# A change to a kernel

A Trainium2 kernel in raw Bass. Each change is traced through the code before it is run; then its result is given, and at the end why.

## The inputs

The reference program's inputs, by name, type and shape:

~~~text
x: float32 [1250, 1024]
src: int32 [21250]
dst: int32 [21250]
edge_weight: float32 [21250]
L0_gnn_bias: float32 [1024]
L1_gnn_rms_w: float32 [1024]
L1_gnn_W_down: float32 [1024, 256]
L1_gnn_Wl: float32 [256, 256]
L1_gnn_Wr: float32 [256, 256]
L1_gnn_att: float32 [4, 64]
L1_gnn_W_up: float32 [256, 1024]
L2_gnn_W: float32 [1024, 1024]
L2_gnn_b: float32 [1024]
L3_gnn_W_self0: float32 [1024, 1024]
L3_gnn_W_neigh0: float32 [1024, 1024]
L3_gnn_b0: float32 [1024]
L3_gnn_W_self1: float32 [1024, 1024]
L3_gnn_W_neigh1: float32 [1024, 1024]
L3_gnn_b1: float32 [1024]
~~~

## The kernel

This version passes the check below. Parts that the changes do not touch are left out, as marked.

~~~python
from contextlib import ExitStack
import concourse.bass as bass
from concourse import mybir
DT = mybir.dt
F32, F32R, I32 = DT.float32, DT.float32r, DT.int32
ALU = mybir.AluOpType
ACT = mybir.ActivationFunctionType
AX = mybir.AxisListType
P = 128
NODES, EDGES = 1250, 21250
FEAT, HID, HEADS = 1024, 256, 4
HEAD_DIM = HID // HEADS
BLOCKS = -(-NODES // P)
ROWS = BLOCKS * P
KB = FEAT // P
HALF = 512
PART = P // 2
QUAD = HALF // P
PAIR = 2 * P
SUB = 53
SUBS = -(-NODES // SUB)
# ... lines 22 to 28 left out
CELL = 11
CELL_VIEW = 2 * P
CELL_COLS = CELL * BLOCKS
BATCH = 4
BATCHES = -(-NODES // (CELL * BATCH))
CELLS = BATCH * BATCHES
WEIGHT_BATCHES = -(-FEAT // (CELL * BATCH))
CELL_ROUNDS = -(-P * ROW_EDGES // CELL_VIEW)
FIELDS = 3
KH = HID // P
QUADS = SUB_TILES // QUAD
FAR_EDGE = 32768.0
NO_NODE = 4 * ROWS
# ... lines 42 to 46 left out
class Memory:
    def __init__(self, nc, ctx, stage):
        self.nc, self.ctx, self.stage, self.named, self.gathered = nc, ctx, stage, [], []
    def sb(self, name, shape, dtype=F32, side=None):
        return self.ctx.enter_context(self.nc.sbuf_tensor(f"{self.stage}_{name}", shape, dtype, side=side))
# ... lines 52 to 61 left out
    def clear(self):
# ... lines 63 to 67 left out
        for first, last in zip([n for n in numbers if n - 1 not in numbers], ends):
            self.nc.gpsimd.sem_clear(range(first, last + 1))
        self.nc.all_engine_barrier(sem_only=True)
def setup(nc, io, g, edge_fields):
    with ExitStack() as ctx:
        m = Memory(nc, ctx, "setup")
        iota_i = m.sb("iota_i", [P, ROWS], I32)
# ... lines 75 to 80 left out
        att = m.sb("att", [P, KH])
# ... lines 82 to 109 left out
        def _(pool):
            pool.iota(iota_i[:, :], pattern=[[1, ROWS]], base=0, channel_multiplier=0).then_inc(made, 1)
            pool.iota(row_i[:, :], pattern=[[0, 1]], base=0, channel_multiplier=1).then_inc(made, 1)
            pool.iota(node_i[:, :], pattern=[[SUB, SUBS]], base=0, channel_multiplier=1).then_inc(made, 1)
# ... lines 114 to 123 left out
        def _(act):
            act.wait_ge(one_ready, 1)
            for part in range(2):
                nc.scalar.activation(g["counts_t"][:, part * BLOCKS // 2:(part + 1) * BLOCKS // 2, :],
                                     g["one"][:, :].unsqueeze(2).to_broadcast([P, BLOCKS // 2, ROWS]), ACT.Copy,
                                     scale=0.0)
            for part in range(2):
                clear_weights(nc, g, part)
        @block.vector
        def _(dve):
# ... lines 134 to 145 left out
            nc.vector.tensor_copy(sub_nodes[:, 0, :],
                                  iota_i[:, 0:SUB * SUBS].rearrange("p (b n) -> p b n", n=SUB)[:, :, 0])
            dve.drain()
            nc.vector.tensor_scalar(cell_nodes[:, 1, :], cell_nodes[:, 0, :], float(CELL - 1), None, ALU.add)
            nc.vector.tensor_scalar(sub_nodes[:, 1, :], sub_nodes[:, 0, :], float(SUB - 1), None, ALU.add)
# ... lines 151 to 158 left out
            def find(nodes, hit, count):
                wide = [P, count, ROW_GROUPS]
                nc.vector.tensor_tensor(hit[:, 0], nodes[:, 1, :].unsqueeze(2).to_broadcast(wide),
                                        spans[:, 0, :].unsqueeze(1).to_broadcast(wide), ALU.is_ge)
                nc.vector.tensor_tensor(hit[:, 1], nodes[:, 0, :].unsqueeze(2).to_broadcast(wide),
# ... lines 164 to 194 left out
            nc.vector.tensor_scalar(lower[:, :], row[:, :], float(PART), -float(PART), ALU.is_ge, ALU.mult)
            nc.vector.tensor_scalar(g["part_sign"][:, 0:1], row[:, :], float(PART), -1.0, ALU.is_lt, ALU.mult)
            nc.vector.tensor_scalar(g["part_sign"][:, 1:2], row[:, :], float(PART), -1.0, ALU.is_ge, ALU.mult)
            nc.vector.tensor_scalar(g["pick"][:, :, :],
                                    g["iota"][:, 0:QUADS * HEADS].unsqueeze(2).to_broadcast([P, QUADS * HEADS, PART]),
# ... lines 200 to 204 left out
            nc.vector.tensor_scalar(held_row[:, 1:2], held_row[:, 0:1], float(SUB), None, ALU.is_lt)
# ... lines 206 to 210 left out
            for h in range(HEADS):
                k, r = h // 2, h % 2 * PART
                nc.vector.tensor_copy(g["att_rows"][r:r + PART, k, HEADS + h:HEADS + h + 1], att[r:r + PART, k:k + 1])
# ... lines 214 to 245 left out
def gather_fields(nc, g, edge_fields, landed):
    nc.gpsimd.indirect_dma_start(g["fields"][:, :, :].rearrange("g e f -> g (e f)"), None,
                                 edge_fields.rearrange("(r n) f -> r (n f)", n=GROUP),
                                 bass.IndirectOffsetOnAxis(g["cell_row"][0:CELLS, :], 0)).then_inc(landed, 16)
def clear_weights(nc, g, part):
    span = slice(part * WEIGHT_BATCHES // 2, (part + 1) * WEIGHT_BATCHES // 2)
    return nc.scalar.activation(g["weights_held"][0:CELL_COLS, span, :],
# ... lines 253 to 256 left out
def build_graph(nc, g, edge_fields, wt_d, w_hi, w_lo, xt_first, xt_d):
# ... lines 258 to 262 left out
    with nc.Fori(0, rounds), ExitStack() as ctx:
        m = Memory(nc, ctx, "build")
        fields = g["fields"]
        key, part, weight = (fields[:, :, n].bitcast(F32) for n in range(FIELDS))
# ... lines 267 to 324 left out
        def _(dve):
# ... lines 326 to 333 left out
            nc.vector.tensor_copy(part, fields[:, :, 1]).then_inc(part_made, 1)
            dve.wait_ge(fields_turned, 4)
            for n, held in enumerate((edge_key, edge_src)):
                nc.vector.tensor_copy(held[:, :, :].rearrange("p g t -> p t g"),
# ... lines 338 to 340 left out
            def make_hot(b):
                s, tiles = b % 2, slice(b * BATCH, (b + 1) * BATCH)
                for hot, held, width, ready in ((src_hot[s], edge_src, P, src_ready),
# ... lines 344 to 350 left out
                    nc.vector.tensor_tensor(
                        hot[:, :, :], g["iota"][:, 0:width].unsqueeze(1).to_broadcast(wide),
                        held[:, tiles, :].rearrange("p g t -> p (g t)").unsqueeze(2).to_broadcast(wide),
                        ALU.is_equal).then_inc(ready, 1)
            def add_counts(b):
                nodes = slice(b * BATCH * CELL, (b + 1) * BATCH * CELL)
                held = g["counts_t"][:, :, nodes]
                dve.wait_ge(counted, b + 1)
                nc.vector.tensor_tensor(held, count_ps[b % 2][:, :].rearrange("p (n a) -> p a n", a=BLOCKS),
                                        held.bitcast(F32), ALU.add).then_inc(added, 1)
            def add_weights(b):
                held = g["weights_held"][0:CELL_COLS, b, :]
                dve.wait_ge(cells_done, b + 1)
                nc.vector.tensor_tensor(held, weight_ps[b % 2][:, :], held, ALU.add).then_inc(weight_out, 1)
# ... lines 365 to 411 left out
        def _(pe):
            for n, (held, made) in enumerate(((key, key_made), (part, part_made))):
                pe.wait_ge(made, 1)
                for t in range(2):
                    nc.tensor.transpose(turn_ps[0][:, (2 * n + t) * CELLS:(2 * n + t + 1) * CELLS],
                                        held[:, t * P:(t + 1) * P], g["ident"][0:CELLS, 0:CELLS])\
# ... lines 418 to 468 left out
def picked(g, first, end):
    return g["pick"][:, first:end, :].rearrange("p x n -> p (x n)")
def rows(dram, tile):
    return dram[bass.ds(tile * P, P), :]
class WeightSplit:
    def __init__(self, m, name, dram, width, blocks=KB, scale=None):
        self.dram, self.width, self.blocks, self.scale = dram, width, blocks, scale
# ... lines 476 to 482 left out
    def load(self, sp):
        for k in range(self.blocks):
            if k >= self.slots:
                sp.wait_ge(self.raw_free, k - self.slots + 1)
            sp.dma_start(self.raw[:, k % self.slots, :], self.dram[k * P:(k + 1) * P, :])\
# ... lines 488 to 512 left out
    return last
class Norm:
    def __init__(self, m):
        self.stats = m.sb("ln_stats", [P, 2, 6])
        self.mean_var = m.sb("ln_mean_var", [P, 2])
        self.rstd = m.sb("ln_rstd", [P, 1])
        self.var_ready, self.std_ready = m.sem("ln_var_ready"), m.sem("ln_std_ready")
    def root(self, act, nc, g, n):
        act.wait_ge(self.var_ready, n)
        nc.scalar.activation(self.rstd[:, :], self.mean_var[:, 1:2], ACT.Sqrt, bias=g["eps"][:, :])\
            .then_inc(self.std_ready, 1)
    def program(self, dve, nc, out, x, n):
        for h in range(2):
            nc.vector.bn_stats(self.stats[:, h, :], x[:, h * HALF:(h + 1) * HALF])
        dve.drain()
        nc.vector.bn_aggr(self.mean_var[:, :], self.stats[:, :, :]).then_inc(self.var_ready, 1)
        dve.wait_ge(self.std_ready, n)
        nc.vector.reciprocal(self.rstd[:, :], self.rstd[:, :])
        dve.drain()
        return nc.vector.tensor_scalar(out, x, self.mean_var[:, 0:1], self.rstd[:, :], ALU.subtract,
# ... lines 533 to 539 stand in the diff
        w = WeightSplit(m, "down", io["L1_gnn_W_down"], HID, scale=rms_w)
        left = WeightSplit(m, "left", io["L1_gnn_Wl"], HID, blocks=KH)
        right = WeightSplit(m, "right", io["L1_gnn_Wr"], HID, blocks=KH)
        bias = m.sb("bias", [P, FEAT])
        x = m.sb("x", [P, 2, FEAT])
        y = m.sb("y", [P, 2, FEAT])
        xt_hi = [m.sb(f"xt_hi{u}", [P, KB, P], F32R) for u in range(2)]
        xt_lo = [m.sb(f"xt_lo{u}", [P, KB, P], F32R) for u in range(2)]
        xt = [xt_first, m.sb("xt1", [P, KB, P])]
        yt_hi = m.sb("yt_hi", [P, KB, P], F32R)
        yt_lo = m.sb("yt_lo", [P, KB, P], F32R)
        square = m.sb("square", [P, FEAT])
        rms = m.sb("rms", [P, 2, 2])
        down = m.sb("down", [P, HID])
        xl = m.sb("xl", [P, 2, HID])
        xr = [m.sb(f"xr_{part}", [P, 2, HID], F32R) for part in ("hi", "lo")]
        att_row = m.sb("att_row", [P, HID])
        loop_sum = m.sb("loop_sum", [P, HID])
        loop_score = m.sb("loop_score", [P, 2, HEADS])
        dt_hi = m.sb("dt_hi", [P, KH, P], F32R)
        dt_lo = m.sb("dt_lo", [P, KH, P], F32R)
        norm = Norm(m)
        y_ps = m.ps("y_ps", [P, FEAT])
        yt_ps = m.ps("yt_ps", [P, KB * P])
        down_ps = m.ps("down_ps", [P, HID])
        dt_ps = m.ps("dt_ps", [P, HID])
        xl_ps = m.ps("xl_ps", [P, HID])
        xr_ps = m.ps("xr_ps", [P, HID])
        names = "rms_ready bias_ready w_lo_ready xt_hi_ready xt_lo_ready multiplied y_ps_free bias_added normed turned " \
                "squared yt_hi_ready yt_lo_ready down_whole down_ready down_turned dt_hi_ready dt_lo_ready " \
                "xl_whole xl_ready xr_hi_ready xr_lo_ready xr_ready xr_whole att_ready best_clear first_loaded last_scored"
        s = {n: m.sem(n) for n in names.split()}
        x_ready, xt_ready, y_stored = m.sems("x_ready"), m.sems("xt_ready"), m.sems("y_stored")
# ... lines 573 to 591 stand in the diff
        def messages_stored(engine, tiles):
            for u in range(2):
                engine.wait_ge(xl_stored[u], 16 * ((tiles + 1 - u) // 2))
        def scores_stored(engine, tiles):
            for u in range(2):
                engine.wait_ge(xr_stored[u], 48 * ((tiles + 1 - u) // 2))
        @block.sync
        def _(sp):
            def load_turned(tile):
                u = tile % 2
                if tile >= 2:
                    sp.wait_ge(s["xt_lo_ready"], tile - 1)
                sp.dma_start(xt[u][:, :, :].rearrange("p b n -> p (b n)"), rows(io["x_t"], tile))\
                    .then_inc(xt_ready[u], 16)
            def load_plain(tile):
                u = tile % 2
                if tile >= 2:
                    sp.wait_ge(s["y_ps_free"], tile - 1)
                sp.dma_start(x[:, u, :], rows(io["x"], tile)).then_inc(x_ready[u], 16)
            def store_normed(tile):
# ... lines 612 to 614 left out
            def store_heads(tile):
                u = tile % 2
                sp.wait_ge(s["xl_ready"], tile + 1)
                sp.dma_start(rows(xl_d, tile), xl[:, u, :]).then_inc(xl_stored[u], 16)
                sp.wait_ge(s["xr_lo_ready"], tile + 1)
                for d, part in zip(xr_d, xr):
                    sp.dma_start(rows(d, tile), part[:, u, :].bitcast(F32)).then_inc(xr_stored[u], 16)
                sp.wait_ge(s["xr_whole"], tile + 1)
                if tile < BLOCKS - 1:
                    sp.dma_start(rows(loop_d, tile), loop_score[:, u, :]).then_inc(xr_stored[u], 16)
# ... lines 625 to 636 left out
            window = bass.ds(first_edge, WINDOW)
# ... lines 638 to 640 left out
            for tile in range(BLOCKS):
# ... lines 642 to 644 left out
                if tile == EARLY + 2:
# ... lines 646 to 648 left out
                    own_messages(sp, 0, EARLY * P // SUB, range(HEADS))
                    own_scores(sp, 0, EARLY * P // SUB)
# ... lines 651 to 656 left out
            own_messages(sp, EARLY * P // SUB, SUBS, range(HEADS // 2))
            scores_stored(sp, BLOCKS - 1)
            sp.wait_ge(xr_stored[(BLOCKS - 1) % 2], 48 * (BLOCKS // 2) - 16)
            sp.wait_ge(s["last_scored"], 2 * 16 * (SUBS - LAST_ROW // SUB))
# ... lines 661 to 664 left out
        def _(pe):
            def multiply(tile, half):
                u = tile % 2
                passes = [(part, k) for part in range(3) for k in range(KB)]
                for n in range(half * len(passes) // 2, (half + 1) * len(passes) // 2):
                    part, k = passes[n]
# ... lines 671 to 673 left out
                    if part == 1 and k == 0:
                        pe.wait_ge(s["xt_lo_ready"], tile + 1)
                    if part == 2 and tile == 0:
                        pe.wait_ge(s["w_lo_ready"], k + 1)
                    held, weight = ((xt_hi, w_hi), (xt_lo, w_hi), (xt_hi, w_lo))[part]
                    for a in range(0, FEAT, HALF):
                        last = nc.tensor.matmul(y_ps[:, a:a + HALF], held[u][:, k, :], weight[:, k, a:a + HALF],
# ... lines 681 to 691 left out
            def multiply_turned(tile):
                pe.wait_ge(s["yt_lo_ready"], tile + 1)
                pe.wait_ge(s["down_ready"], tile)
                product(nc, down_ps, yt_hi, yt_lo, w, width=HID).then_inc(s["down_whole"], 1)
            def turn_down(tile):
                pe.wait_ge(s["down_ready"], tile + 1)
                pe.wait_ge(s["dt_lo_ready"], tile)
                for k in range(KH):
# ... lines 700 to 702 left out
            def multiply_down(tile):
                pe.wait_ge(s["dt_lo_ready"], tile + 1)
                pe.wait_ge(s["xr_ready"], tile)
                product(nc, xl_ps, dt_hi, dt_lo, left, width=HID)
                product(nc, xr_ps, dt_hi, dt_lo, right, width=HID).then_inc(s["xl_whole"], 1)
# ... lines 708 to 724 left out
        def _(act):
# ... lines 726 to 754 left out
            def take_heads(tile):
# ... lines 756 to 759 left out
                nc.scalar.activation(xr[0][:, u, :], xr_ps[:, :], ACT.Copy).then_inc(s["xr_hi_ready"], 1)
# ... lines 761 to 785 left out
            own_scores(act, EARLY * P // SUB, LAST_ROW // SUB)
            own_scores(act, LAST_ROW // SUB, LAST_ROW // SUB + 1, LAST_ROW % SUB)
# ... lines 788 to 790 left out
            own_messages(act, EARLY * P // SUB, SUBS, range(HEADS // 2, HEADS))
        @block.vector
        def _(dve):
# ... lines 794 to 804 left out
            def finish(tile):
                u = tile % 2
                dve.wait_ge(s["bias_added"], tile + 1)
                if tile >= 2:
                    dve.wait_ge(y_stored[u], 16 * (tile // 2))
                    dve.wait_ge(s["squared"], tile - 1)
                    dve.wait_ge(s["turned"], tile - 1)
                dve.wait_ge(s["multiplied"], tile + 1)
                nc.vector.tensor_tensor(y[:, u, :], y_ps[:, :], x[:, u, :], ALU.add).then_inc(s["y_ps_free"], 1)
                dve.drain()
                norm.program(dve, nc, y[:, u, :], y[:, u, :], tile + 1).then_inc(s["normed"], 1)
# ... lines 816 to 835 left out
            def take_heads(tile):
                u = tile % 2
                dve.wait_ge(s["xr_hi_ready"], tile + 1)
                nc.vector.tensor_tensor(xr[1][:, u, :], xr_ps[:, :], xr[0][:, u, :].bitcast(F32), ALU.subtract)\
                    .then_inc(s["xr_lo_ready"], 1)
                dve.wait_ge(s["xl_ready"], tile + 1)
                nc.vector.tensor_tensor(loop_sum[:, :], xr_ps[:, :], xl[:, u, :], ALU.add)\
                    .then_inc(s["xr_ready"], 1)
# ... lines 844 to 849 left out
                nc.vector.tensor_reduce(loop_score[:, u, :].rearrange("p (t k) -> p k t", t=2),
                                        loop_sum[:, :].rearrange("p (k t d) -> p k t d", k=KH, t=2),
# ... lines 852 to 859 left out
            for tile in range(BLOCKS + 2):
                if tile < BLOCKS:
                    finish(tile)
# ... lines 863 to 881 left out
                if tile == CLEAR:
                    nc.vector.memset(best[:, :, :], 0.0)
                    nc.vector.memset(summed[:, :, :, :], 1.0).then_inc(s["best_clear"], 1)
def attention_stage(nc, g, src_d, dst_d, xl_d, xr_d, best, summed, x1_d, mixed_d, fetched, first_src, dst_wide):
    UNITS = QUADS * KH
    LAST = SUBS * UNITS
# ... lines 888 to 890 left out
    AHEAD_VISIT, AHEAD_NEEDS = 17, -(-len(fetched.mixed) * P // SUB)
    rounds = nc.values_load(g["rounds"][0:1, 1:2], min_val=1, max_val=ROUNDS)
    with nc.Fori(0, rounds) as again, ExitStack() as ctx:
# ... lines 894 to 898 left out
        xr = slots("xr", [P, HID], F32R, 3)
        got = slots("got", [P, SUB_TILES, HID], F32, 3)
# ... lines 901 to 906 left out
        unit_max = slots("unit_max", [P, QUADS, KH])
        new_best = slots("new_best", [P, KH], F32R)
        fall = slots("fall", [P, KH])
        shift = slots("shift", [P, P + 2 * HEADS], F32R)
        shifted_rows = m.sb("shifted_rows", [P, HALF])
        clamped = m.sb("clamped", [P, QUAD, QUADS * HEADS])
        keep = slots("keep", [SUB, HEADS])
        hot = slots("hot", [P, SUB_TILES + 1, SUB])
        weighted = slots("weighted", [P, SUB_TILES, HEADS, HEAD_DIM + 1])
        inverse = m.sb("inverse", [SUB, HEADS])
        mixed = slots("mixed", [SUB, HID])
        nothing = m.sb("nothing", [ROWS - SUB * SUBS, HEAD_DIM])
# ... lines 919 to 923 left out
        src_ready, dst_ready, xr_ready, raw_ready = (
            m.sems(f"{n}_ready", k) for n, k in (("src", 3), ("dst", 3), ("xr", 3), ("raw", RAWS)))
# ... lines 926 to 933 left out
            m.sem(n) for n in
            "fall_ready shift_ready shifted shifted_out turned clamp_ready exp_ready keep_ready hot_ready".split())
        weighed, mixed_in, out_ready = (m.sem(n) for n in "weighed mixed_in out_ready".split())
        mixed_stored = m.sems("mixed_stored")
        block = m.block(gpsimd_works=True)
        @block.sync
        def _(sp):
            def load(j):
                base = sp.value_load(g["edge_first"][0:1, j:j + 1], min_val=0, max_val=P * ROW_EDGES - GROUP)
                edge = sp.snap(base + again * WINDOW, min_val=0, max_val=EDGES_HELD - WINDOW)
                window = bass.ds(edge, WINDOW)
                if j >= 3:
                    sp.wait_ge(got_ready[j % 3][QUADS - 1], 16 * QUAD * (j // 3))
                if j >= 1:
                    sp.dma_start(src[j % 3][:, :], src_d[window].rearrange("(p t) -> p t", p=P))\
                        .then_inc(src_ready[j % 3], 16)
                    sp.wait_ge(far_ready, j)
                    sp.dma_start(dst_wide[:, :], dst_d[window].partition_broadcast(P)).then_inc(dst_wide_ready, 16)
                if j >= 3:
# ... lines 953 to 961 stand in the diff
                    .then_inc(dst_ready[j % 3], 16)
            def fetch(k):
                if k >= RAWS:
                    sp.wait_ge(w_low_ready, k - RAWS + 1)
                sp.dma_start(fetched.raw[k % RAWS][:, :], fetched.rows[k]).then_inc(raw_ready[k % RAWS], 16)
            def load_next():
                base = sp.value_load(g["edge_first"][0:1, 0:1], min_val=0, max_val=P * ROW_EDGES - GROUP)
                edge = sp.snap(base + again * WINDOW + WINDOW, min_val=0, max_val=EDGES_HELD - WINDOW)
                window = bass.ds(edge, WINDOW)
                last = SUBS - 1 - (SUBS - 1) % 3
                sp.wait_ge(got_ready[0][QUADS - 1], 16 * QUAD * (last // 3 + 1))
                sp.dma_start(src[0][:, :], src_d[window].rearrange("(p t) -> p t", p=P)).then_inc(next_loaded, 16)
                sp.wait_ge(far_ready, SUBS)
                sp.dma_start(dst_wide[:, :], dst_d[window].partition_broadcast(P)).then_inc(next_loaded, 16)
            def load_ahead():
                for t, tile in enumerate(fetched.x):
                    sp.dma_start(tile[:, :], rows(x1_d, t)).then_inc(ahead_loaded, 16)
                for b in range(2):
                    sp.wait_ge(mixed_stored[b], 16 * ((AHEAD_NEEDS + 1 - b) // 2))
                for t, tile in enumerate(fetched.mixed):
                    sp.dma_start(tile[:, :], rows(mixed_d, t)).then_inc(ahead_loaded, 16)
            def store(j):
                sp.wait_ge(out_ready, j + 1)
                sp.dma_start(mixed_d[j * SUB:(j + 1) * SUB, :], mixed[j % 2][:, :])\
# ... lines 986 to 990 left out
            for h in range(HEADS):
                sp.dma_start(mixed_d[SUB * SUBS:ROWS, h * HEAD_DIM:(h + 1) * HEAD_DIM], nothing[:, :])\
# ... lines 993 to 1006 left out
            sp.wait_ge(nothing_stored, 16 * HEADS)
# ... lines 1008 to 1013 left out
        def _(pool):
            for j in range(SUBS):
# ... lines 1016 to 1018 left out
                for t in range(SUB_TILES):
# ... lines 1020 to 1023 left out
                    pool.indirect_dma_start(got[s][:, t, :], None, xl_d,
                                            bass.IndirectOffsetOnAxis(src[s][:, t:t + 1], 0))\
                        .then_inc(got_ready[s][t // QUAD], 16)
        @block.tensor
        def _(pe):
            def messages(i):
                j, a, k, b = i // UNITS, i % UNITS // KH, i % KH, i % 2
# ... lines 1031 to 1033 left out
                if i % UNITS == 0:
                    pe.wait_ge(xr_ready[s], 32 * (j // 3 + 1))
# ... lines 1036 to 1044 left out
                nc.tensor.matmul(message_ps[b][:, :], xr[s][:, k * P:(k + 1) * P],
                                 hot_t[s][:, a * HALF:(a + 1) * HALF], start=False, stop=True,
                                 skip_group_check=True).then_inc(message_ready, 1)
            def score(i):
                j, a, k = i // UNITS, i % UNITS // KH, i % KH
# ... lines 1050 to 1052 left out
                nc.tensor.matmul(row_ps[j % 2][:, :], g["att_rows"][:, k, (1 - a) * HEADS:(1 - a) * HEADS + P],
# ... lines 1054 to 1063 left out
            def take_shift(j):
                pe.wait_ge(shift_ready, j + 1)
                for a in range(QUADS):
                    last = nc.tensor.matmul(row_ps[j % 2][:, :], shift[j % 2][:, (1 - a) * HEADS:(1 - a) * HEADS + P],
# ... lines 1068 to 1077 left out
            def mix(j, tiles):
                for t in tiles:
# ... lines 1080 to 1083 left out
                    last = nc.tensor.matmul(mix_ps[j % 2][0:2 * SUB, 0:HEADS * (HEAD_DIM + 1)],
# ... lines 1085 to 1122 left out
        def _(act):
# ... lines 1124 to 1149 left out
            def keep_sums(j):
# ... lines 1151 to 1154 left out
                held = keep[b][:, :].rearrange("p (k t) -> p t k", t=2)
                for part in range(2):
                    last = nc.scalar.activation(held[:, part, :], fall[b][part * PART:part * PART + SUB, :], ACT.Exp)
                last.then_inc(keep_ready, 1)
            def take_shifted(j):
                act.wait_ge(shifted, j + 1)
                if j >= 1:
                    act.wait_ge(turned, j)
                nc.scalar.activation(shifted_rows[:, :], row_ps[j % 2][:, :], ACT.Copy).then_inc(shifted_out, 1)
            def exponentials(j):
                act.wait_ge(clamp_ready, j + 1)
                if j >= 2:
                    act.wait_ge(mixed_in, j - 1)
                nc.scalar.activation(
                    weighted[j % 2][:, :, :, HEAD_DIM].rearrange("p (a t) h -> p t a h", t=QUAD),
                    clamped[:, :, :].rearrange("p t (a h) -> p t a h", a=QUADS), ACT.Exp).then_inc(exp_ready, 1)
            def high(k):
                act.wait_ge(raw_ready[k % RAWS], 16 * (k // RAWS + 1))
                nc.scalar.activation(fetched.hi[k], fetched.raw[k % RAWS][:, :], ACT.Copy).then_inc(w_high_ready, 1)
            find_nodes(0)
            for i in range(LAST + 2 * UNITS):
                j, q = i // UNITS, i % UNITS
                if q == 0 and 2 <= j <= SUBS + 1:
                    exponentials(j - 2)
                if i < LAST:
                    scale(i)
                if q == 1 and 1 <= j <= SUBS:
                    take_rows(j - 1)
# ... lines 1183 to 1190 stand in the diff
        def _(dve):
            def clear(s):
                nc.vector.memset(xr[s][:, :].bitcast(F32), 0.0).then_inc(cleared, 1)
            def bend(i):
                dve.wait_ge(scaled_ready, i + 1)
                if i >= 3:
                    dve.wait_ge(scored, i - 2)
                nc.vector.tensor_tensor(bent[i % 3][:, :], message_ps[i % 2][:, :], scaled[i % 2][:, :], ALU.max)\
                    .then_inc(bent_ready, 1)
            def take_max(j, u):
                a, k = u // KH, u % KH
                dve.wait_ge(spread_out, j * UNITS + u + 1)
                if u == 0:
                    dve.wait_ge(far_ready, j + 1)
                nc.vector.tensor_tensor_reduce(apart[u][:, :], spread_ps[u % 2][:, :],
                                               far[j % 3][:, a * HALF:(a + 1) * HALF], 1.0, best[:, j, k:k + 1],
                                               ALU.subtract, ALU.max, unit_max[j % 2][:, a, k:k + 1])\
                    .then_inc(maxed, 1)
            def take_best(j):
# ... lines 1210 to 1217 left out
                nc.vector.tensor_tensor(shift[b][:, HEADS:2 * HEADS].rearrange("p (k t) -> p k t", t=2),
                                        now.unsqueeze(2).to_broadcast([P, KH, 2]),
                                        g["part_sign"][:, :].unsqueeze(1).to_broadcast([P, KH, 2]), ALU.mult)\
                    .then_inc(shift_ready, 1)
                nc.vector.tensor_tensor(fall[b][:, :], best[:, j, :], now, ALU.subtract).then_inc(fall_ready, 1)
            def keep_best(j):
                dve.wait_ge(fall_ready, j + 1)
                nc.vector.tensor_copy(best[:, j, :], new_best[j % 2][:, :].bitcast(F32))
            def find_edges(j):
                dve.wait_ge(dst_ready[j % 3], 16 * (j // 3 + 1))
                if j >= 2:
                    dve.wait_ge(mixed_in, j - 1)
                wide = [P, SUB_TILES, SUB]
                nc.vector.tensor_tensor(hot[j % 2][:, 0:SUB_TILES, :], g["iota"][:, j * SUB:(j + 1) * SUB].unsqueeze(1)
                                        .to_broadcast(wide), dst[j % 3][:, :].unsqueeze(2).to_broadcast(wide),
                                        ALU.is_equal).then_inc(hot_ready, 1)
            def clamp(j):
                dve.wait_ge(turned, j + 1)
                if j >= 1:
                    dve.wait_ge(exp_ready, j)
                nc.vector.tensor_scalar(clamped[:, :, :], row_ps[j % 2][:, :].rearrange("p (t r) -> p t r", r=P)
                                        [:, :, 0:QUADS * HEADS], BOUND, None, ALU.min).then_inc(clamp_ready, 1)
            def weigh(j, half):
                b, tiles = j % 2, slice(half * QUAD, (half + 1) * QUAD)
                dve.wait_ge(exp_ready, j + 1)
                dve.wait_ge(hot_ready, j + 1)
                nc.vector.tensor_tensor(weighted[b][:, tiles, :, 0:HEAD_DIM].rearrange("p t h d -> p (t h) d"),
                                        got[j % 3][:, tiles, :].rearrange("p t (h d) -> p (t h) d", h=HEADS),
                                        weighted[b][:, tiles, :, HEAD_DIM:].rearrange("p t h d -> p (t h) d")
                                        .to_broadcast([P, QUAD * HEADS, HEAD_DIM]), ALU.mult)\
# ... lines 1248 to 1254 stand in the diff
                dve.drain()
                dve.wait_ge(mixed_in, j + 1)
                nc.vector.tensor_tensor(whole, mix_ps[b][0:SUB, 0:HEADS * (HEAD_DIM + 1)]
                                        .rearrange("p (h d) -> p h d", h=HEADS), whole, ALU.add)
                dve.drain()
                nc.vector.tensor_scalar(inverse[:, :], whole[:, :, HEAD_DIM], 1e-16, None, ALU.add)
                dve.drain()
                nc.vector.reciprocal(inverse[:, :], inverse[:, :])
                dve.drain()
                if j >= 2:
                    dve.wait_ge(mixed_stored[b], 16 * (j // 2))
                nc.vector.tensor_tensor(mixed[b][:, :].rearrange("p (h d) -> p h d", h=HEADS), whole[:, :, 0:HEAD_DIM],
                                        inverse[:, :].unsqueeze(2).to_broadcast([SUB, HEADS, HEAD_DIM]), ALU.mult)\
                    .then_inc(out_ready, 1)
            def low(k):
                dve.wait_ge(w_high_ready, k + 1)
                nc.vector.tensor_tensor(fetched.lo[k], fetched.raw[k % RAWS][:, :], fetched.hi[k].bitcast(F32),
                                        ALU.subtract).then_inc(w_low_ready, 1)
            for s in range(3):
                clear(s)
            for s in range(2):
                nc.vector.memset(hot[s][:, SUB_TILES, :], 0.0)
                nc.vector.memset(shift[s][:, :].bitcast(F32), 0.0)
            dve.drain()
            nc.vector.memset(nothing[:, :], 0.0).then_inc(nothing_made, 1)
            dve.wait_ge(g["own_loaded"], 16 * (2 * HEADS + 3 * 2))
            for i in range(LAST + 3 * UNITS):
# ... lines 1282 to 1302 stand in the diff
    def __init__(self, m, io):
        self.w_hi = [m.sb(f"w_hi{k}", [P, FEAT], F32R, side="right") for k in range(3)]
        self.w_lo = [m.sb(f"w_lo{k}", [P, FEAT], F32R, side="right") for k in range(3)]
        self.up_hi = [m.sb(f"up_hi{k}", [P, FEAT], F32R, side="right") for k in range(KH)]
        self.up_lo = [m.sb(f"up_lo{k}", [P, FEAT], F32R, side="right") for k in range(KH)]
        self.raw = [m.sb(f"raw{r}", [P, FEAT], side="right") for r in range(KB - 3)]
        self.x = [m.sb(f"x{t}", [P, FEAT], side="right") for t in range(2)]
        self.mixed = [m.sb(f"mixed{t}", [P, HID], side="right") for t in range(4)]
        self.rows = [rows(io["L1_gnn_W_up"], k) for k in range(KH)] + [rows(io["L2_gnn_W"], k) for k in range(KB)]
        self.hi = [t[:, :] for t in self.up_hi + self.w_hi]
        self.lo = [t[:, :] for t in self.up_lo + self.w_lo]
GCN, GCN_SUM, SELF, NEIGH, HIDDEN_SUM, SELF_NEXT, NEIGH_NEXT, LAST_SUM = range(8)
def layers_stage(nc, g, io, mixed_d, x1_d, x2_d, x3_d, self_d, hidden_d, out_d, fetched):
    DENSE, SUMS, TURNED = (GCN, SELF, NEIGH, SELF_NEXT, NEIGH_NEXT), (GCN_SUM, HIDDEN_SUM, LAST_SUM), (SELF, SELF_NEXT)
    PHASES, LAST = 8, BLOCKS - 1
    MIXED_SLOTS, UP_SLOTS, UP_AHEAD, MIXED_AHEAD = len(fetched.mixed), 3, 2, 3
    SPLIT, RAWS = len(fetched.w_hi), len(fetched.raw)
    WEIGHTS = {SELF: io["L3_gnn_W_self0"], NEIGH: io["L3_gnn_W_neigh0"], SELF_NEXT: io["L3_gnn_W_self1"],
               NEIGH_NEXT: io["L3_gnn_W_neigh1"]}
    STORED = {GCN: x2_d, GCN_SUM: x3_d, SELF: self_d, HIDDEN_SUM: hidden_d, SELF_NEXT: self_d, LAST_SUM: out_d}
# ... lines 1323 to 1339 left out
    with ExitStack() as ctx:
        m = Memory(nc, ctx, "layers")
        parts_hi = m.sb("parts_hi", [P, BLOCKS - KH, FEAT], F32R)
        parts_lo = m.sb("parts_lo", [P, BLOCKS - KH, FEAT], F32R)
        hi = [parts_hi[:, t, :] for t in range(BLOCKS - KH)] + [t[:, :] for t in fetched.up_hi]
        lo = [parts_lo[:, t, :] for t in range(BLOCKS - KH)] + [t[:, :] for t in fetched.up_lo]
# ... lines 1346 to 1353 left out
        mixed_hi = [m.sb(f"mixed_hi{s}", [P, KH, P], F32R) for s in range(2)]
        mixed_lo = [m.sb(f"mixed_lo{s}", [P, KH, P], F32R) for s in range(2)]
# ... lines 1356 to 1373 left out
        def mixed_turn(t):
            return turn_ps[:, t % 2 * HALF:t % 2 * HALF + KH * P]
        def stored(engine, phase, t):
            o = output(phase, t)
            engine.wait_ge(y_stored[o % 2], 16 * (o // 2 + 1))
        block = m.block(gpsimd_works=True)
        @block.sync
        def _(sp):
            def load_mixed(t):
                sp.wait_ge(mixed_turned, t - MIXED_SLOTS + 1)
                sp.dma_start(mixed[t % MIXED_SLOTS][:, :], rows(mixed_d, t)).then_inc(mixed_ready[t % MIXED_SLOTS], 16)
# ... lines 1385 to 1497 left out
        def _(pe):
            def turn_mixed(t):
# ... lines 1500 to 1505 left out
                for k in range(KH):
# ... lines 1507 to 1509 left out
            def multiply_up(t):
# ... lines 1511 to 1513 left out
                for k in range(KH):
                    for p, (rows_in, w) in enumerate(((mixed_hi, fetched.up_hi), (mixed_hi, fetched.up_lo),
                                                      (mixed_lo, fetched.up_hi))):
                        for a in (0, HALF):
                            last = nc.tensor.matmul(up_ps[:, a:a + HALF], rows_in[t % 2][:, k, :], w[k][:, a:a + HALF],
                                                    start=(k == 0 and p == 0), stop=(k == KH - 1 and p == 2))
# ... lines 1520 to 1554 left out
            def add_up(phase, t, tiles):
# ... lines 1556 to 1562 left out
                for k in tiles:
                    if t == 0 and k == LAST:
                        pe.wait_ge(y_ps_free, n)
                    for part in (hi, lo):
                        for a in (0, HALF):
                            last = nc.tensor.matmul(y_ps[n % 2][:, a:a + HALF], counts[c % 2][:, k, :],
                                                    part[k][:, a:a + HALF], start=(k == 0 and part is hi),
                                                    stop=(k == LAST and part is lo))
# ... lines 1571 to 1574 left out
            def add_up_last():
# ... lines 1576 to 1578 left out
                for a in (0, HALF):
                    for k in range(BLOCKS):
                        for part in (hi, lo):
                            last = nc.tensor.matmul(y_ps[n % 2][:, a:a + HALF], counts[c % 2][:, k, :],
                                                    part[k][:, a:a + HALF], start=(k == 0 and part is hi),
                                                    stop=(k == LAST and part is lo))
# ... lines 1585 to 1622 left out
        def _(act):
# ... lines 1624 to 1641 left out
            def take_turned(phase, t):
                act.wait_ge(turned, turn_number(phase, t) + 1)
                if phase == GCN and t >= BLOCKS - KH:
# ... lines 1645 to 1687 left out
        def _(dve):
# ... lines 1689 to 1775 left out
            def finish_last():
# ... lines 1777 to 1779 left out
                for h in range(2):
                    columns = slice(h * HALF, (h + 1) * HALF)
# ... lines 1782 to 1792 left out
                for h in range(2):
                    columns = slice(h * HALF, (h + 1) * HALF)
# ... lines 1795 to 1822 left out
                        finish_gcn(t)
                    if (phase, t) == (LAST_SUM, LAST):
                        finish_last()
                    elif phase in (HIDDEN_SUM, LAST_SUM):
                        finish_sum(phase, t)
                    if phase + 1 in TURNED and t < KB:
                        weight_low(phase + 1, t)
                    if phase == GCN_SUM and t + 2 < BLOCKS:
                        add_loops(t + 2)
                    if phase in TURNED and t < LAST:
                        take_turned(phase, t + 1)
                    if phase in TURNED and t == LAST:
                        for k in range(KB):
                            weight_low(phase + 1, k)
                    if phase in TURNED:
                        finish_self(phase, t)
                    if phase in (NEIGH, NEIGH_NEXT):
                        take_dense(phase, t)
def graph_layers(nc, io, out):
    def dram(name, shape):
        return nc.dram_tensor(name, shape, F32, kind="Internal").ap()
    x1_d, x2_d, x3_d = (dram(f"x{n}_d", [ROWS, FEAT]) for n in (1, 2, 3))
    self_d, hidden_d = dram("self_d", [ROWS, FEAT]), dram("hidden_d", [ROWS, FEAT])
    xl_d, mixed_d = dram("xl_d", [ROWS, HID]), dram("mixed_d", [ROWS, HID])
    xr_d = [dram(f"xr_{x}_d", [ROWS, HID]) for x in ("hi", "lo")]
    loop_d = dram("loop_d", [ROWS, HEADS])
    wt_d = dram("wt_d", [WEIGHT_BATCHES * BATCH * CELL, ROWS])
    with ExitStack() as ctx:
        m = Memory(nc, ctx, "all")
        g = {
            "ident": m.sb("ident", [P, P]),
            "ident_r": m.sb("ident_r", [P, P], F32R),
            "eps": m.sb("eps", [P, 1]),
            "rms_eps": m.sb("rms_eps", [P, 1]),
            "one": m.sb("one", [P, 1]),
            "table_loaded": m.sb("table_loaded", [P, 1]),
            "degree": m.sb("degree", [P, BLOCKS]),
            "root": m.sb("root", [P, BLOCKS]),
            "inverse": m.sb("inverse", [P, BLOCKS]),
            "counts_d": dram("counts_d", [ROWS, BLOCKS * P]),
            "own_loaded": m.sem("own_loaded"),
        }
        with ExitStack() as edges:
            m = Memory(nc, edges, "edges")
            g |= {
                "iota": m.sb("iota", [P, ROWS]),
                "node": m.sb("node", [P, SUBS]),
                "part_sign": m.sb("part_sign", [P, 2]),
                "pick": m.sb("pick", [P, QUADS * HEADS, PART], F32R),
                "att_rows": m.sb("att_rows", [P, KH, P + 2 * HEADS]),
                "far_node": m.sb("far_node", [P, SUBS]),
                "cell_base": m.sb("cell_base", [P, 1]),
                "cell_row": m.sb("cell_row", [P, 1], I32),
                "edge_first": m.sb("edge_first", [1, SUBS], I32),
                "rounds": m.sb("rounds", [1, 2], I32),
            }
            with ExitStack() as inner:
                dense = ExitStack()
                m = Memory(nc, dense, "dense")
                w_hi = m.sb("w_hi", [P, KB, FEAT], F32R, side="right")
                w_lo = m.sb("w_lo", [P, KB, FEAT], F32R, side="right")
                xt_first = m.sb("xt_first", [P, KB, P], side="right")
                with ExitStack() as tables:
                    m = Memory(nc, tables, "held")
                    g["counts_t"] = m.sb("counts_t", [P, BLOCKS, ROWS], F32R)
                    g["fields"] = m.sb("fields", [CELLS, CELL_VIEW, FIELDS], I32)
                    g["weights_held"] = m.sb("weights_held", [P, WEIGHT_BATCHES, BATCH * P])
                    setup(nc, io, g, io["edge_fields"])
# ... lines 1891 to 1897 stand in the diff
                            dst_wide)
                dense.close()
                fetched = Fetched(Memory(nc, ctx, "fetched"), io)
                attention_stage(nc, g, io["src_held"], io["dst_held"], xl_d, xr_d, best, summed, x1_d, mixed_d, fetched,
                                first_src, dst_wide)
        layers_stage(nc, g, io, mixed_d, x1_d, x2_d, x3_d, self_d, hidden_d, out, fetched)
def kernel(**inputs):
    import numpy as np
    import concourse.bacc as bacc
    from concourse.bass_utils import run_bass_kernel_spmd
    edges = {n: np.asarray(inputs[n]) for n in ("src", "dst", "edge_weight")}
    def pad(a, size, value):
        return np.concatenate([a, np.full(size - a.shape[0], value, a.dtype)])
    def columns(a):
        return np.ascontiguousarray(a.reshape(-1, P).T)
    dst_held = pad(edges["dst"], EDGES_HELD, NO_NODE)
    src_held = pad(edges["src"], EDGES_HELD, 0)
    weight_held = pad(edges["edge_weight"], EDGES_HELD, 0)
    x = np.concatenate([np.asarray(inputs["x"]), np.zeros((ROWS - NODES, FEAT), np.float32)])
    arrays = {
        "x": x,
        "x_t": np.ascontiguousarray(x.reshape(BLOCKS, P, KB, P).transpose(0, 3, 2, 1)).reshape(ROWS, FEAT),
# ... lines 1920 to 1934 left out
    out = nc.dram_tensor("out", (ROWS, FEAT), F32, kind="ExternalOutput").ap()
# ... lines 1936 to 1938 left out
~~~

## The check

Each version is built for the chip and then run in the instruction-level simulator with its race detector on. The run must end, and the outputs must be finite and agree with the reference within bounds. A version can fail by a data race, a semaphore race, a deadlock, NaN or inf, wrong values, a read of memory that it has not written, or a refusal by the build. The simulator fills memory that was never written with NaN and refuses most reads of bytes that still belong to an earlier tile.

## Change 1, to the kernel above

~~~diff
--- before.py
+++ after.py
@@ -533,7 +533,7 @@
                                        ALU.mult)
 def front_stage(nc, g, io, w_hi, w_lo, xt_first, x1_d, xl_d, xr_d, loop_d, best, summed, first_src, dst_wide):
     EARLY, CLEAR, LAST_FILL = BLOCKS - 3, 4, 48
-    LAST_ROW = (BLOCKS - 1) * P
+    LAST_ROW, OWN_ROWS = (BLOCKS - 1) * P, 56
     with ExitStack() as ctx:
         m = Memory(nc, ctx, "front")
         rms_w = m.sb("rms_w", [P, KB])
@@ -573,19 +573,20 @@
         xl_stored, xr_stored = m.sems("xl_stored"), m.sems("xr_stored")
         block = m.block()
         def own_messages(engine, first, end, heads):
-            span = slice(first * SUB, end * SUB)
-            own_xl = xl_d[span, :].rearrange("(j n) (h d) -> n j h d", n=SUB, h=HEADS)
             for h in heads:
-                engine.dma_start(summed[:, first:end, h, 0:HEAD_DIM], own_xl[:, :, h, :]).then_inc(g["own_loaded"], 16)
-        def own_scores(engine, first, end, nodes=SUB):
-            span = slice(first * SUB, first * SUB + (end - first) * nodes)
-            scores = loop_d[span, :].rearrange("(j n) (t k) -> t n j k", n=nodes, t=2)
+                own_xl = bass.AP(xl_d.tensor, first * SUB * HID + h * HEAD_DIM,
+                                 [[HID, OWN_ROWS], [SUB * HID, end - first], [1, HEAD_DIM]])
+                engine.dma_start(summed[0:OWN_ROWS, first:end, h, 0:HEAD_DIM], own_xl).then_inc(g["own_loaded"], 16)
+        def own_scores(engine, first, end, nodes=PART):
             for t in range(2):
-                engine.dma_start(best[t * PART:t * PART + nodes, first:end, :], scores[t])\
+                scores = bass.AP(loop_d.tensor, first * SUB * HEADS + t * KH,
+                                 [[HEADS, nodes], [SUB * HEADS, end - first], [1, KH]])
+                engine.dma_start(best[t * PART:t * PART + nodes, first:end, :], scores)\
                     .then_inc(g["own_loaded"], 16)
         def last_scores(engine, t):
             for j in range(LAST_ROW // SUB, SUBS):
-                first, end = max(j * SUB, LAST_ROW), (j + 1) * SUB
+                first = max(j * SUB, LAST_ROW)
+                end = min(j * SUB + PART, first + 16 * ((ROWS - first) // 16))
                 engine.dma_start(best[t * PART + first - j * SUB:t * PART + end - j * SUB, j, :],
                                  loop_score[first - LAST_ROW:end - LAST_ROW, (BLOCKS - 1) % 2, t * KH:(t + 1) * KH])\
                     .then_inc(s["last_scored"], 16)
@@ -953,9 +954,10 @@
                     sp.wait_ge(shifted, j - 2)
                 else:
                     sp.wait_ge(cleared, j + 1)
+                held = min(PART, 32 * ((ROWS - j * SUB) // 32))
                 for part in range(2):
-                    sp.dma_start(xr[j % 3][part * PART:part * PART + SUB, :].bitcast(F32),
-                                 xr_d[part][j * SUB:(j + 1) * SUB, :]).then_inc(xr_ready[j % 3], 16)
+                    sp.dma_start(xr[j % 3][part * PART:part * PART + held, :].bitcast(F32),
+                                 xr_d[part][j * SUB:j * SUB + held, :]).then_inc(xr_ready[j % 3], 16)
                 if j >= 3:
                     sp.wait_ge(hot_ready, j - 2)
                 sp.dma_start(dst[j % 3][:, :], dst_d[window].rearrange("(p t) -> p t", p=P))\
@@ -1183,8 +1185,8 @@
                 if q == (0 if j == 0 else 2) and j + 1 < SUBS:
                     find_nodes(j + 1)
                 if q == 3 and 1 <= j <= SUBS:
+                    take_shifted(j - 1)
                     keep_sums(j - 1)
-                    take_shifted(j - 1)
                 if q == 3 and j in SPLIT_VISITS:
                     high(SPLIT_VISITS.index(j))
         @block.vector
@@ -1248,7 +1250,7 @@
                     .then_inc(weighed, 1)
             def finish(j):
                 b = j % 2
-                whole = summed[:, j]
+                whole = summed[0:SUB, j]
                 dve.wait_ge(keep_ready, j + 1)
                 nc.vector.tensor_tensor(whole, whole, keep[b][:, :].unsqueeze(2)
                                         .to_broadcast([SUB, HEADS, HEAD_DIM + 1]), ALU.mult)
@@ -1282,21 +1284,23 @@
                 j, q = i // UNITS, i % UNITS
                 if q == 0 and 2 <= j <= SUBS + 1:
                     clamp(j - 2)
-                if i < LAST:
-                    bend(i)
-                if q == 0 and 2 <= j <= SUBS + 1:
                     weigh(j - 2, 0)
                     weigh(j - 2, 1)
-                if q == 1 and 3 <= j <= SUBS + 2:
-                    finish(j - 3)
                 if q == 2 and 1 <= j <= SUBS:
-                    for u in range(3):
-                        take_max(j - 1, u)
+                    take_max(j - 1, 0)
+                    take_max(j - 1, 1)
                 if q == 3 and 1 <= j <= SUBS:
                     take_max(j - 1, 3)
                     take_best(j - 1)
+                if i < LAST:
+                    bend(i)
+                if q == 2 and 1 <= j <= SUBS:
+                    take_max(j - 1, 2)
+                if q == 3 and 1 <= j <= SUBS:
                     find_edges(j - 1)
                     keep_best(j - 1)
+                if q == 3 and 3 <= j <= SUBS + 2:
+                    finish(j - 3)
                 if q == 0 and j - 1 in SPLIT_VISITS:
                     low(SPLIT_VISITS.index(j - 1))
 class Fetched:
@@ -1891,7 +1895,7 @@
                     build_graph(nc, g, io["edge_fields"], wt_d, w_hi, w_lo, xt_first, io["x_t"])
                 m = Memory(nc, inner, "heads")
                 best = m.sb("best", [P, SUBS, KH])
-                summed = m.sb("summed", [SUB, SUBS, HEADS, HEAD_DIM + 1])
+                summed = m.sb("summed", [PART, SUBS, HEADS, HEAD_DIM + 1])
                 first_src = m.sb("first_src", [P, SUB_TILES], I32)
                 dst_wide = m.sb("dst_wide", [P, WINDOW], I32)
                 front_stage(nc, g, io, w_hi, w_lo, xt_first, x1_d, xl_d, xr_d, loop_d, best, summed, first_src,
~~~

### Trace

1. The hunks in order.
 - `OWN_ROWS = 56` is added beside `LAST_ROW`.
 - `own_messages` and `own_scores` become hand-built DRAM patterns that copy 56 and 64 partitions into `summed` and `best`. `last_scores` has a new `end`.
 - The attention load of `xr` copies `held` rows per half instead of 53.
 - ScalarE issues `take_shifted` before `keep_sums`.
 - `finish` slices `summed[0:SUB, j]`.
 - The VectorE visit loop is reordered: `weigh` before `bend`, some `take_max` and `take_best` before `bend`, and `finish` from q 1 to the end of q 3.
 - `summed` grows from 53 to 64 partitions.

2. Constants: ROWS = 1280, SUBS = 24, LAST_ROW = 1152, EARLY = 7, PART = 64, KH = 2. `take_max` uses u = 0..3, so UNITS = 4 and QUADS = 2.

3. Do the overlapping source patterns leave written DRAM?
 - `own_messages(0, 16)` reads to row 15·53+55 = 850, inside tile 6, where the old read also ended (847).
 - `own_messages(16, 24)` reads to 23·53+55 = 1274, below 1280 and in tile 9, as the old 1271 was.
 - Destination `[56, n, 64]` matches `[[256,56],[53·256,n],[1,64]]`. Only the source repeats rows, which the Trainium skill's DMA page allows; it forbids repeats in a destination. The later dimensions step along `summed`'s own row, and partitions come from dim 0.

4. `own_scores`:
 - (0, 16) reads to row 858, still tile 6.
 - (16, 21) reads to 20·53+63 = 1123, tile 8, where the old 1112 also lay.
 - (21, 22, 39) reads 1113..1151.
 - None reaches tile 9, which `store_heads` does not store to `loop_d`.
 - Destinations t = 0 and t = 1 are partitions 0..63 and 64..127, disjoint.

5. `last_scores`:
 - j = 21: first 1152, end min(1177, 1280) = 1177, so partitions 39..63, beside the 0..38 of step 4.
 - j = 22: 1166 to min(1230, 1278) = 1230, 64 rows.
 - j = 23: 1219 to min(1283, 1267) = 1267, 48 rows, so partitions 48..63 keep the memset's 0.0. Those are nodes 1267 and up, beyond NODES = 1250.
 - The `loop_score` rows end at 115, in bounds.

6. Counts. `own_loaded`: messages 4+2+2 = 8 and scores 3·2 = 6 give 16·14, equal to `16 * (2 * HEADS + 3 * 2)`. `last_scored`: 2·16·3 = 96, equal to its wait. Both close.

7. `xr` load. `held` is 64 for j up to 22 (1280−1166 = 114 gives min(64, 96)). For j = 23, 61 gives 32, so rows 1219..1250 are loaded. Node 1249 is row 30 and is covered. Rows 32..63 of slot 2 keep j = 20's finite values. Edges have dst below 1250 or NO_NODE, so no edge selects a node above 1249. `xr_ready` still gets 32 per visit. The overwrite is guarded by `shifted, j - 2` or `cleared, j + 1`, which cover the whole tile.

8. Do rows 53..63, now real values of the next group, reach a result? `keep_sums` takes 53 rows from partitions 0 and 64, `hot` has SUB columns, and `finish` uses 53. Whether `hot_t` masks these rows is in left-out setup lines. If it does, they multiply zero. If not, they alter only edges of another group, which `clamp` bounds and `hot` multiplies by zero. All values are finite, so this closes both ways.

9. `finish(j-3)` now follows `take_best(j-1)`. Is `fall` overwritten too early? `take_best(j-1)` writes `fall[(j-1)%2]`, read by `keep_sums(j-3)`. The wait `keep_ready, j-2` in `finish(j-3)` no longer precedes it. However, `bend(4j+2)` has waited for `scaled_ready` 4j+3, and ScalarE runs `scale(4j+2)` after `keep_sums(j-3)`. The Trainium skill's PSUM page states that queue is strict FIFO. The exponentials wait in `weigh(j-3)` gives the same order one visit sooner.

10. Is `keep` overwritten too early? `keep_sums(j-1)` writes `keep[(j-1)%2]`, which `finish(j-3)` multiplies by. Formerly `finish(j-3)` ran before `take_best(j-1)`, so `fall_ready` j ordered it. Now `fall_ready` j comes first, so a separate wait is needed. Lines 1151 to 1154 open `keep_sums` and are left out. `b` and the `fall_ready` wait account for two of four, leaving room for a conditional wait such as one on `out_ready`. The printed lines do not show it; this remains open. Moving `take_shifted` ahead fits a `keep_sums` that blocks on `finish`.

11. If `keep_sums(j-1)` waits for `finish(j-3)`, is there a cycle? `finish(j-3)` needs `keep_ready` j−2 from an earlier visit, `mixed_in` j−2 following `weigh(j-3)` at (j−1, 0), and `mixed_stored`. On VectorE it follows `bend(4j+3)`, whose `scale` ScalarE issued before. `high` then feeds `low` in the next visit. No cycle. The last trip j = 26, q = 3 runs `finish(23)`, inside LAST + 12.

12. `weigh(j-2)` before `bend(4j)`: its `exp_ready` j−1 comes from `exponentials(j-2)`, first in ScalarE's visit (j, 0), needing `clamp(j-2)` just issued and `mixed_in` j−3. `hot_ready` j−1 comes from the previous q 3. Nothing there needs `bend(4j)`. `got` was consumed by messages already seen through earlier bends.

13. `take_max(j-1, 0..1)` before `bend(4j+2)`: `spread_out` comes from TensorE after `take_rows(j-1)`, which ScalarE issues at (j, 1) after `scale(4j+1)`. Bends through 4j+1 are done. TensorE would hang if it placed these spreads behind `score(4j+2)`. A score lagging its message by one unit puts `score(4j+1)` there instead. Likewise `take_max(j-1, 3)` needs `score(4j+2)` at most, already released by `bend(4j+2)`. The TensorE loop is left out, so this stays a residual risk.

14. `mix_ps[b]`: `finish(j-3)` still precedes `weigh(j-1)` at (j+1, 0), and thus mix(j−1). `hot` is guarded by `mixed_in`. `row_ps` is read by `clamp` before `bend(4j)` as before. `keep_best` still waits `fall_ready`, and `whole` on 53 partitions matches `keep` and `mix_ps`. Growing `summed` adds partitions, not bytes per partition, since the allocator reserves on all 128.

15. All sizes, counts and padding cases close. The riskiest access is `keep_sums(j-1)` against `finish(j-3)`; a wait in lines 1151 to 1154 would close it, and no printed line contradicts one. Second is a TensorE order cycle. With no printed failure, the forecast is a pass, with a data race on `keep` as the main alternative.

Verdict before the run: it passes the check (chance of passing: 69 in 100).

### Result

The version passed the check. It also gave the right result on a Trainium2 chip.

## Why change 1 passed

A near version produced NaN or inf:

~~~text
NonfiniteError: xl_d has 192 nan elements, 0.5859375%
~~~

From that version to this one:

~~~diff
--- before.py
+++ after.py
@@ -534,5 +534,5 @@
 def front_stage(nc, g, io, w_hi, w_lo, xt_first, x1_d, xl_d, xr_d, loop_d, best, summed, first_src, dst_wide):
     EARLY, CLEAR, LAST_FILL = BLOCKS - 3, 4, 48
-    LAST_ROW = (BLOCKS - 1) * P
+    LAST_ROW, OWN_ROWS = (BLOCKS - 1) * P, 56
     with ExitStack() as ctx:
         m = Memory(nc, ctx, "front")
@@ -576,6 +576,6 @@
             for h in heads:
                 own_xl = bass.AP(xl_d.tensor, first * SUB * HID + h * HEAD_DIM,
-                                 [[HID, PART], [SUB * HID, end - first], [1, HEAD_DIM]])
-                engine.dma_start(summed[:, first:end, h, 0:HEAD_DIM], own_xl).then_inc(g["own_loaded"], 16)
+                                 [[HID, OWN_ROWS], [SUB * HID, end - first], [1, HEAD_DIM]])
+                engine.dma_start(summed[0:OWN_ROWS, first:end, h, 0:HEAD_DIM], own_xl).then_inc(g["own_loaded"], 16)
         def own_scores(engine, first, end, nodes=PART):
             for t in range(2):
@@ -1848,5 +1848,5 @@
     x1_d, x2_d, x3_d = (dram(f"x{n}_d", [ROWS, FEAT]) for n in (1, 2, 3))
     self_d, hidden_d = dram("self_d", [ROWS, FEAT]), dram("hidden_d", [ROWS, FEAT])
-    xl_d, mixed_d = dram("xl_d", [ROWS + PART, HID]), dram("mixed_d", [ROWS, HID])
+    xl_d, mixed_d = dram("xl_d", [ROWS, HID]), dram("mixed_d", [ROWS, HID])
     xr_d = [dram(f"xr_{x}_d", [ROWS, HID]) for x in ("hi", "lo")]
     loop_d = dram("loop_d", [ROWS, HEADS])
~~~

The place where it could most easily have broken is the source of `own_messages(..., EARLY * P // SUB, SUBS, ...)`. The last group starts at row 23·53 = 1219. `store_heads` writes `xl_d` through `rows(xl_d, tile)` for ten tiles only, so rows 0..1279 hold data. With `[[HID, OWN_ROWS], [SUB * HID, end - first], [1, HEAD_DIM]]` and `OWN_ROWS` = 56, the last row read is 1274.

The near version copied `PART` = 64 rows per group, up to row 1282. It widened `xl_d` to `[ROWS + PART, HID]`, so the access stayed in bounds, but the printed lines write nothing to rows 1280..1282. Three rows of 64 columns are 192 elements. One head's copy of groups 16..23 is 64·8·64 = 32768 elements, and 192 of those is 0.5859375%, exactly the message. It does not say which head or queue.

The rule comes from the check: memory never written holds NaN. The code gives the row counts. `finish` needs only `summed[0:SUB, j]`, 53 rows, so 56 is enough.

The trace in hindsight. The forecast was right. Step 3 decided it: row 15·53+55 = 850 and row 23·53+55 = 1274 both recount, and the second lies below 1280, exactly the bound that the near version crossed.

Step 8 on `hot_t`, step 10 on `keep`, step 12 on `got` and step 13 on TensorE's order rest wholly or partly on left-out lines. Step 13's one-unit lag of `score` is a guess. The pass shows that the race detector found no race on `keep` and that the reordered visits do not deadlock in the simulator; the chip run separately gave the right result. Which left-out line orders `keep_sums` after `finish` remains unseen.

To carry over. When a copy of fixed-size groups is widened so that groups overlap, compute the last row of the last group against the rows actually stored. Enlarging the source tensor only turns an out-of-bounds read into a read of unwritten memory.
